# Wider VectorE column-address runs loaded in two parts, and filler matmuls that keep TensorE busy in the edge loop

A Trainium2 kernel in Tile, reviewed for correctness before it was run.

## The reference

~~~python
import numpy as np
import jax
import jax.numpy as jnp
def _softmax(x, axis=-1):
    return jax.nn.softmax(x, axis=axis)
def _gelu(x):
    return jax.nn.gelu(x, approximate=True)
def _silu(x):
    return jax.nn.silu(x)
def _sigmoid(x):
    return jax.nn.sigmoid(x)
def _layernorm(x, axis=-1, eps=1e-05):
    m = jnp.mean(x, axis=axis, keepdims=True)
    v = jnp.var(x, axis=axis, keepdims=True)
    return (x - m) / jnp.sqrt(v + eps)
def _scatter_add(tgt, idx, src, axis=0):
    return tgt.at[idx].add(src)
def _segment_sum(src, seg, n):
    return jax.ops.segment_sum(src, seg, n)
kernel_name = 'mk_gnn_resnorm_d1_gnn_r8_db2771'
def setup_inputs(seed: int=0):
    np.random.seed(seed)
    _w = jnp.asarray
    def _rec_inputs():
        import jax
        import jax.numpy as jnp
        _gk = jax.random.key(seed)
        x = -0.000202 + 1 * jax.random.normal(jax.random.fold_in(_gk, 1), (6250, 128), jnp.float32)
        _s = jax.random.randint(jax.random.fold_in(_gk, 2), (100000,), 0, 6250, jnp.int32)
        _d = jax.random.randint(jax.random.fold_in(_gk, 3), (100000,), 0, 6250, jnp.int32)
        _loop = jnp.arange(6250, dtype=jnp.int32)
        src = jnp.concatenate([_s, _d, _loop])
        dst = jnp.concatenate([_d, _s, _loop])
        _o = jnp.argsort(dst, stable=True)
        src = src[_o]
        dst = dst[_o]
        edge_attr_128 = -6.47781e-05 + 0.999943 * jax.random.normal(jax.random.fold_in(_gk, 11), (206250, 128), jnp.float32)
        return (x, src, dst, edge_attr_128)
    x, src, dst, edge_attr_128 = _rec_inputs()
    def _L0_gnn_setup():
        import jax, jax.numpy as jnp
        import numpy as np
        N_NODES = 6250
        N_EDGES = 200000
        DIM_H = 128
        N_HEADS = 8
        OUT_DIM = DIM_H // N_HEADS
        key = jax.random.key(seed)
        ks = jax.random.split(key, 7)
        scale = 1.0 / np.sqrt(DIM_H)
        return {'h': jax.random.normal(ks[0], (N_NODES, DIM_H), dtype=jnp.float32), 'edge_attr': jax.random.normal(ks[1], (N_EDGES, DIM_H), dtype=jnp.float32), 'WQ': jax.random.normal(ks[2], (DIM_H, DIM_H), dtype=jnp.float32) * scale, 'WK': jax.random.normal(ks[3], (DIM_H, DIM_H), dtype=jnp.float32) * scale, 'WV': jax.random.normal(ks[4], (DIM_H, DIM_H), dtype=jnp.float32) * scale, 'WE': jax.random.normal(ks[5], (DIM_H, DIM_H), dtype=jnp.float32) * scale, 'edge_index': jax.random.randint(ks[6], (2, N_EDGES), 0, N_NODES, dtype=jnp.int64)}
    _L0_gnn_all = _L0_gnn_setup()
    _L0_gnn_in = {k: v for k, v in _L0_gnn_all.items() if k in ('WQ', 'WK', 'WV', 'WE')}
    del _L0_gnn_all
    return {'x': x, 'src': src, 'dst': dst, 'edge_attr_128': edge_attr_128, 'L0_gnn_WQ': _L0_gnn_in['WQ'], 'L0_gnn_WK': _L0_gnn_in['WK'], 'L0_gnn_WV': _L0_gnn_in['WV'], 'L0_gnn_WE': _L0_gnn_in['WE']}
def reference(x, src, dst, edge_attr_128, L0_gnn_WQ, L0_gnn_WK, L0_gnn_WV, L0_gnn_WE):
    import jax
    import jax.numpy as jnp
    def _L0_gnn_ref(h, edge_attr, WQ, WK, WV, WE, edge_index):
        import jax, jax.numpy as jnp
        import numpy as np
        N_NODES = 6250
        N_EDGES = 200000
        DIM_H = 128
        N_HEADS = 8
        OUT_DIM = DIM_H // N_HEADS
        N = h.shape[0]
        H, D = (N_HEADS, OUT_DIM)
        Qh = (h @ WQ).reshape(N, H, D)
        Kh = (h @ WK).reshape(N, H, D)
        Vh = (h @ WV).reshape(N, H, D)
        Eh = (edge_attr @ WE).reshape(-1, H, D)
        src, dst = (edge_index[0], edge_index[1])
        inv_sqrt_d = 1.0 / np.sqrt(D).astype(np.float32)
        score = jnp.einsum('ehd,ehd,ehd->eh', Kh[src], Qh[dst], Eh) * inv_sqrt_d
        score = jnp.exp(jnp.clip(score, -5.0, 5.0))
        msg = Vh[src] * score[:, :, None]
        wV = jax.ops.segment_sum(msg, dst, num_segments=N)
        Z = jax.ops.segment_sum(score, dst, num_segments=N)
        h_out = wV / (Z[:, :, None] + 1e-06)
        return h_out.reshape(N, H * D)
    edge_index = jnp.stack([src, dst])
    x = _layernorm(x + _L0_gnn_ref(x, edge_attr_128, L0_gnn_WQ, L0_gnn_WK, L0_gnn_WV, L0_gnn_WE, edge_index), axis=-1)
    return x
_drawn_inputs = setup_inputs
def setup_inputs(seed=0):
    import zlib
    import numpy as np
    out = dict(_drawn_inputs(seed))
    spreads = {}
    factors = {}
    for name, (base, spread) in spreads.items():
        noise = np.random.default_rng([zlib.crc32(name.encode()), seed]).standard_normal(out[name].shape)
        drawn = base * np.exp(spread * noise) if base else spread * noise
        out[name] = jnp.asarray(drawn.astype(out[name].dtype))
    for name, factor in factors.items():
        out[name] = (out[name] * factor).astype(out[name].dtype)
    return out
~~~

## The kernel before

This version passed the check below.

Parts that the change does not touch are left out, as marked.

~~~python
from contextlib import ExitStack
import concourse.bass as bass
import concourse.tile as tile
from concourse import mybir
from concourse.bass import ds
from concourse._compat import with_exitstack
F32 = mybir.dt.float32
I32 = mybir.dt.int32
BF16 = mybir.dt.bfloat16
U8 = mybir.dt.uint8
AF = mybir.ActivationFunctionType
ALU = mybir.AluOpType
AX = mybir.AxisListType
P = 128
N, E, D, H, DH = 6250, 206250, 128, 8, 16
NT = (E + P - 1) // P
EPAD = NT * P
B = 4
G = 4
HW = 64
HALF = 16
DRIFT = 24
LEFT, RIGHT = 1, 1
XC = LEFT + N + RIGHT
MW = D + H
CH = 8
GB = 13
XB = 12
LOCK = XB + 6
STEP = 3
GLEAD = 2
OHB = 3
TAIL = 8
NX = 7
LAST = NT - TAIL
QL = N // P
HEAD = 132
NG = (NT + G - 1) // G
AHEAD = 2
EB = 6
SLAG = 2
WT = 8
RC = 16
NJ = (NT + WT - 1) // WT
QW = 42
QP = 3
QROWS = QP * QW
QLOOK = 3
QREG = 16
COL0 = 40
COLP = (11,5)
COLN = 16
COLV = 70
COLL = 8
ROWB = 44
ROWR = 6
ROWN = 16
ROWL = 3
ROWW = 320
RING = 4096
MR = 3 * WT + 2
QR = 5
SUMS = 8
XT_AT = RING + P
NB = (N + P - 1) // P
def cut_batches():
    out, t = [], 0
    while t < NT:
        k = B
        if t >= NT - TAIL:
            k = 2 if NT - t > 3 else 1
        out.append(range(t, t + k))
        t += k
    return out
def column_tiles():
    batches = cut_batches()
    at = (COL0 + k * COLP[0] // COLP[1] for k in range(len(batches)))
    return [batches[b][-1] for b in at if b < len(batches) and batches[b][-1] < NT - TAIL - 4 * B]
def col_runs(v):
    n = len(column_tiles()) * (P - COLV, COLV)[v]
    return -(-n // (COLN * P))
def column_runs(srcT, v):
    import numpy as np
    cols = srcT.reshape(NT, P)[column_tiles()]
    cols = (cols[:, :P - COLV], cols[:, P - COLV:])[v].ravel()
    runs = np.zeros((col_runs(v) * P, COLN), cols.dtype)
    runs.ravel()[:len(cols)] = cols
    return np.ascontiguousarray(runs.reshape(col_runs(v), P, COLN).transpose(1, 0, 2).reshape(P, -1))
def row_tiles():
    batches = cut_batches()
    at = (ROWB + k * P // ROWR for k in range(len(batches)))
    return [batches[b][B - 2] for b in at if b < len(batches) and batches[b][-1] < NT - TAIL - 4 * B]
def row_runs():
    return -(-len(row_tiles()) * P // (ROWN * P))
def row_numbers(srcT):
    import numpy as np
    rows = srcT.reshape(NT, P)[row_tiles()].ravel()
    runs = np.zeros((row_runs() * P, ROWN), rows.dtype)
    runs.ravel()[:len(rows)] = rows
    return np.ascontiguousarray(runs.reshape(row_runs(), P, ROWN).transpose(1, 0, 2).reshape(P, -1))
def pair_of(t):
    return (t // (2 * G), t // G % 2) if t < LAST else (NT, 1)
def pair_start(k):
    return (2 * k * G * N + NT // 2) // NT - DRIFT
def window_start(t):
    k, half = pair_of(t)
    return QL * P + HW if k == NT else pair_start(k) + HALF * half
def q_built(j):
    return min(NB, (j * N // NJ + 3 * P - 1) // P)
@with_exitstack
def edge_attention(ctx: ExitStack, tc: tile.TileContext, x, xT, srcT, srcA, srcV, srcR, dstT, dstB, dst0, bnd, loB, onB, onQ, eaT,
                   wq, wkv, we, out, kv, qtab, qs, relD, relO):
    nc = tc.nc
    cp = ctx.enter_context(tc.tile_pool(name="const", bufs=1))
    xz = cp.tile([P, XC, 2], F32, name="xz")
    xT_sb = xz[:, :, 0]
    C0 = min(NT, HEAD)
    src_sb = [cp.tile([P, C0], I32, name="src0"), cp.tile([P, max(1, NT - C0)], I32, name="src1")]
    nc.sync.dma_start(src_sb[0], srcT[:, :C0])
    wkv_sb = cp.tile([D, 2 * D], F32, name="wkv_sb")
    nc.scalar.dma_start(wkv_sb, wkv)
    wq_sb = cp.tile([D, D], F32, name="wq_sb")
    we_sb = cp.tile([D, D], F32, name="we_sb")
    nc.scalar.dma_start(we_sb, we)
    nc.scalar.dma_start(wq_sb, wq)
    steps5 = cp.tile([MR, WT * HW], BF16, name="steps5")
    steps_q = cp.tile([QR, QROWS], BF16, name="steps_q")
    nc.sync.dma_start(steps_q, onQ)
    nc.sync.dma_start(steps5, onB)
    ones = cp.tile([P, 1], F32, name="ones")
    nc.vector.memset(ones, 1.0)
    iota_f = cp.tile([P, P], F32, name="iota_f")
    shift = cp.tile([P, 3 * P], F32, name="shift")
    ident = cp.tile([P, P], F32, name="ident")
    onehots = [cp.tile([P, 2, B, P], F32, name=f"onehot{i}") for i in range(OHB)]
    cnt_i = cp.tile([1, 1], I32, name="cnt_i")
    batches = cut_batches()
    nbat = len(batches)
    col_batches = [t // B for t in column_tiles()]
    row_batches = [t // B for t in row_tiles()]
    row_at = cp.tile([P, row_runs(), ROWN], I32, name="row_at")
    kv_flat = kv.rearrange("n f -> (n f)")
    col_at = [cp.tile([P, col_runs(v), COLN], I32, name=f"col_at{v}") for v in range(2)]
    def src_col(t):
        return src_sb[0][:, t:t + 1] if t < C0 else src_sb[1][:, t - C0:t - C0 + 1]
    with ExitStack() as fast:
        ip = fast.enter_context(tc.tile_pool(name="init", bufs=1))
        ep = fast.enter_context(tc.tile_pool(name="edges", bufs=EB))
        cuts = [XC * i // NX for i in range(NX + 1)]
        for i, (a, b) in enumerate(zip(cuts, cuts[1:])):
            st = ep.tile([P, CH * P], F32, name="ea")
            nc.sync.dma_start(st[:, :b - a], xT[:, a:b])
            if i % 2:
                nc.vector.tensor_copy(xT_sb[:, a:b], st[:, :b - a])
            else:
                nc.scalar.copy(xT_sb[:, a:b], st[:, :b - a])
        lo_sb = ip.tile([P, 2, 2], I32, name="lo_sb")
        nc.scalar.dma_start(lo_sb, loB.rearrange("(g p) h -> p g h", p=P))
        io_i = ip.tile([P, 3 * P], I32, name="io_i")
        nc.gpsimd.iota(io_i, pattern=[[1, 3 * P]], base=-P, channel_multiplier=-1)
        io2 = ip.tile([P, P], I32, name="io2")
        nc.gpsimd.iota(io2, pattern=[[1, P]], base=0, channel_multiplier=0)
        nc.vector.tensor_scalar(shift[:HW], io_i[:HW], 0, None, op0=ALU.is_equal)
        nc.vector.tensor_scalar(shift[HW:], io_i[HW:], HALF - HW, None, op0=ALU.is_equal)
        nc.vector.tensor_scalar(ident, io_i[:, P:2 * P], 0, None, op0=ALU.is_equal)
        for h in range(2):
            for tl in onehots:
                nc.vector.memset(tl[:, h, :, HW - HW * h:P - HW * h], 0.0)
        nc.vector.tensor_copy(iota_f, io2)
        dB_sb = [ip.tile([P, WT * P], I32, name="dB_sb", bufs=1)]
        nc.scalar.dma_start(dB_sb[0][:min(P, NJ)], dstB[:min(P, NJ)])
        bnd_c = ip.tile([P, (NJ + P - 1) // P], I32, name="bnd_c")
        nc.scalar.dma_start(bnd_c, bnd[1:].rearrange("o (g p) -> p (o g)", p=P))
        starts = ip.tile([1, NJ], I32, name="starts")
        nc.scalar.dma_start(starts, dst0)
        bnd_r = ip.tile([1, NJ], I32, name="bnd_r")
# ... lines 177 to 179 left out
        third = ip.tile([P, 1], I32, name="third")
        nc.gpsimd.iota(third, pattern=[[0, 1]], base=0, channel_multiplier=21846)
        nc.vector.tensor_scalar(third, third, 16, None, op0=ALU.arith_shift_right)
        node = ip.tile([P, 1], F32, name="node")
        nc.vector.tensor_copy(node, third)
        cn = ip.tile([P, 16], F32, name="cn")
        nc.vector.memset(cn, 0.0)
        counts = []
        def count(rows, cl, vals, hi):
            nc.vector.tensor_scalar(cl, vals, 0.0, float(hi), op0=ALU.max, op1=ALU.min)
            nc.vector.tensor_tensor(cl, cl, vals, op=ALU.is_equal)
            nc.vector.tensor_reduce(cn[:rows, len(counts):len(counts) + 1], cl, axis=AX.X, op=ALU.add)
            counts.append(rows)
        def from_window(i):
            a, k = i * P, min(P, NJ - i * P)
            if i == len(dB_sb):
                dB_sb.append(ip.tile([P, WT * P], I32, name="dB_sb", bufs=1))
                nc.sync.dma_start(dB_sb[i][:k], dstB[a:a + k])
            yield
            d = dB_sb[i]
            w = ip.tile([P, 1], F32, name="wq0", bufs=2)
            nc.vector.tensor_tensor(w[:k], d[:k, :1], bnd_c[:k, i:i + 1], op=ALU.min)
            r = ip.tile([P, WT * P], BF16, name="relq", bufs=1)
            nc.vector.tensor_scalar(r[:k], d[:k], w[:k], None, op0=ALU.subtract)
            nc.sync.dma_start(relD[a:a + k, 0], r[:k])
            cl = ep.tile([P, CH * P], F32, name="ea")
            nc.vector.tensor_tensor(cl[:k], r[:k], r[:k], op=ALU.mult)
            r2 = ip.tile([P, WT * P], BF16, name="relq2", bufs=1)
# ... lines 208 to 210 left out
            v = ip.tile([P, WT * P], BF16, name="relv", bufs=1)
# ... lines 212 to 214 left out
            cl = ep.tile([P, CH * P], F32, name="ea")
            u = ip.tile([P, 2, WT * P], BF16, name="relo", bufs=1)
# ... lines 217 to 224 left out
            v = ip.tile([P, WT * P], BF16, name="relv", bufs=1)
            nc.vector.tensor_tensor(v[:k], cl[:k], u[:k, 1], op=ALU.subtract)
            nc.sync.dma_start(relO[a:a + k, 2], v[:k])
            for rel, hi in ((r, QW - 1), (u[:, 0], HW - 1)):
                yield
                cl = ep.tile([P, CH * P], F32, name="ea")
# ... lines 231 to 234 left out
        def count_inside():
            nc.vector.tensor_reduce(cn[:, :1], cn, axis=AX.X, op=ALU.add)
            pc = psT.tile([1, 1], F32, name="pc", tag="oT")
            nc.tensor.matmul(pc, cn[:, :1], ones, start=True, stop=True)
            nc.vector.tensor_copy(cnt_i, pc)
        gp = fast.enter_context(tc.tile_pool(name="gather", bufs=GB))
        wp = fast.enter_context(tc.tile_pool(name="work", bufs=3))
        rp = fast.enter_context(tc.tile_pool(name="rows", bufs=2))
        sp = fast.enter_context(tc.tile_pool(name="sums", bufs=7))
        psE = fast.enter_context(tc.tile_pool(name="psE", bufs=1, space=bass.MemoryType.PSUM))
        psQ = fast.enter_context(tc.tile_pool(name="psQ", bufs=1, space=bass.MemoryType.PSUM))
        psT = fast.enter_context(tc.tile_pool(name="psT", bufs=2, space=bass.MemoryType.PSUM))
        psA = fast.enter_context(tc.tile_pool(name="psA", bufs=2, space=bass.MemoryType.PSUM))
        psX = fast.enter_context(tc.tile_pool(name="psX", bufs=1, space=bass.MemoryType.PSUM))
        psM = fast.enter_context(tc.tile_pool(name="psM", bufs=1, space=bass.MemoryType.PSUM))
        rows5 = [cp.tile([MR, P], BF16, name=f"rows5{i}") for i in range(3)]
        for tl in rows5:
            nc.vector.memset(tl, 1.0)
        exp_p = psX.tile([P, B, H], F32, name="exp_p")
        def pair_bank(i, name, shape):
            pool, tag = ((psE, "eps"), (psT, "oT"), (psQ, "qps"), (psT, "oT"))[i % 4]
            return pool.tile(shape, F32, name=name, tag=tag)
        KB = 4
        def table(b0):
            st = ep.tile([P, CH * P], F32, name="ea").rearrange("p (k f) -> p k f", k=KB)
# ... lines 260 to 282 left out
        def q_rows(q):
            n = min(P, N - q * P)
            ps = psT.tile([P, D], F32, name="qrows", tag="oT")
            nc.tensor.matmul(ps[:n], xT_sb[:, LEFT + q * P:LEFT + q * P + n], wq_sb, start=True, stop=True)
            yield ps
            st = wp.tile([P, QP, D], BF16, name="qst", bufs=2)
            r1 = wp.tile([P, D], F32, name="qr1", bufs=2)
# ... lines 290 to 292 left out
            yield nc.vector.tensor_tensor(st[:n, 2, :], r1[:n], st[:n, 1, :], op=ALU.subtract)
            nc.sync.dma_start(qs[q * P * QP:(q * P + n) * QP].rearrange("(p s) f -> p s f", s=QP), st[:n])
            built.append(q)
        def build_q(until, now):
            while qwork or (now and len(built) < until):
                if not qwork:
                    qwork.append([q_rows(len(built)), 0])
                qwork[0][1] += 1
                if next(qwork[0][0], None) is None:
                    qwork.pop()
                if not now:
                    break
        def load_q(j):
            if j >= NJ or j in loaded:
                return
            if j % QREG == 0:
                regs[:] = nc.values_load_multi_w_load_instructions(
                    starts[0:1, j:min(NJ, j + QREG)], engines=(mybir.EngineType.SP,),
                    min_val=0, max_val=(N - QW) * QP,
                    skip_runtime_bounds_check_because="starts are bounded by bnd")[1]
            loaded[j] = wp.tile([QROWS, D], BF16, name="qw", bufs=QLOOK + 2)
            nc.sync.dma_start(loaded[j], qs[ds(regs[j % QREG], QROWS), :])
        rows_q = [cp.tile([QR, WT * P], BF16, name=f"rows_q{i}") for i in range(3)]
        for tl in rows_q:
            nc.vector.memset(tl, 1.0)
        def load_rel(c):
            if c < NJ and c not in rels:
                rels[c] = rows_q[c % 3]
                nc.sync.dma_start(rels[c][:3], relD[c])
        chunks, aggs, sums, st8, expanded = {}, {}, {}, {}, {}
        ohs, ohTs = {}, {}
        def load_chunk(c):
            if c in chunks or c * CH >= NT:
                return
            n = min(CH, NT - c * CH) * P
            tl = ep.tile([P, CH * P], F32, name="ea")
            nc.sync.dma_start(tl[:, :n], eaT[:, c * CH * P:c * CH * P + n])
            chunks[c] = tl
        def ea_tiles(t, n):
            load_chunk(t // CH)
            j = t % CH * P
            return chunks[t // CH][:, j:j + n * P]
        def lag(b):
            return max(STEP, 12 - (b - LOCK) // 32)
        col_tiles, xz_bytes = {}, xz.rearrange("p n z -> p (n z)").bitcast(U8)
        used = [0]
        copied, projected = [0, 0], []
        share = [P - COLV, COLV]
        ahead, read, at_hand = [[], []], [0, 0], [None, None]
        def addresses(v):
            while len(ahead[v]) < 2 and read[v] < len(col_batches) * share[v]:
                r = read[v] // COLN
                read[v] += COLN
                ahead[v].append(nc.values_load_multi_w_load_instructions(
                    col_at[v][r % P:r % P + 1, r // P],
                    engines=((mybir.EngineType.Activation, mybir.EngineType.DVE)[v],),
                    min_val=XT_AT + 8 * LEFT - 4, max_val=XT_AT + 8 * (LEFT + N - 1),
                    skip_runtime_bounds_check_because="edges name nodes")[1])
        def column(at, n, dt):
            at = at.with_bounds(min_val=XT_AT + 8 * LEFT - 4, max_val=XT_AT + 8 * (LEFT + N - 1),
                                guaranteed_mod_val=0, out_of_modulus=4)
            return xz_bytes[:, ds(at - XT_AT, n)].bitcast(dt)
        def due(b, v, part):
            n = int((b + part - 1 - COL0 + COLL) * COLP[1] * share[v] / COLP[0] + 1e-6) // (1 + v) * (1 + v)
            return min(n, len(col_batches) * share[v])
        def copy(v):
            c, (k, i) = copied[v] % COLN, divmod(copied[v], share[v])
            if c == 0:
                addresses(v)
                at_hand[v] = ahead[v].pop(0)
            copied[v] += 1 + v
            if k not in col_tiles:
                col_tiles[k] = wp.tile([P, P], F32, name="xcol", bufs=6)
            to, at = col_tiles[k], at_hand[v]
            if v:
                i += share[0]
                nc.vector.tensor_tensor(to.bitcast(I32)[:, i:i + 2], column(at[c], 8, I32),
                                        column(at[c + 1], 8, I32), op=ALU.bitwise_or)
            else:
                nc.scalar.copy(to[:, i:i + 1], column(at[c], 4, F32))
        def columns(b, part=1.0):
            while copied[0] < due(b, 0, part):
                copy(0)
        def run(b, part):
            left = due(b, 1, part) - copied[1]
            if left >= COLN // 2 or 0 < left == len(col_batches) * share[1] - copied[1]:
                for i in range(COLN // 2):
                    if i == COLN // 4:
                        yield
                    if copied[1] < len(col_batches) * share[1]:
                        copy(1)
        row_tile, row_done, row_reg = {}, [0], [None]
        row_total = len(row_batches) * P
        def load_single(b, part):
            due = min(int((b + part - ROWB + ROWL) * ROWR) + P, row_total)
            while row_done[0] < due:
                k, i = divmod(row_done[0], P)
                c = row_done[0] % ROWN
                if c == 0:
                    r = row_done[0] // ROWN
                    row_reg[0] = nc.values_load_multi_w_load_instructions(
                        row_at[r % P:r % P + 1, r // P], engines=(mybir.EngineType.SP,),
                        min_val=0, max_val=(N - 1) * 2 * D, skip_runtime_bounds_check_because="edges name nodes")[1]
                if k not in row_tile:
                    row_tile[k] = rp.tile([P, ROWW], F32, name="rowkv")
                nc.sync.dma_start(row_tile[k][i:i + 1, :2 * D + 1], kv_flat[ds(row_reg[0][c], 2 * D + 1)][None, :])
                row_done[0] += 1
        def place_rows(b):
            if b in row_batches:
                nc.scalar.copy(gathered[b][:, B - 2, :], row_tile.pop(row_batches.index(b))[:, :2 * D])
        def project_columns(b):
            if b not in col_batches:
                return
            g = gathered[b]
            k = col_batches.index(b)
            pk = psT.tile([P, 2 * D], F32, name="colkv", tag="oT")
            nc.tensor.matmul(pk, col_tiles.pop(k), wkv_sb, start=True, stop=True)
            projected.append((g, pk))
        def place_columns():
            while projected:
                g, pk = projected.pop()
                nc.scalar.copy(g[:, B - 1, :], pk)
        def gather(b, made=None):
            rows, f = (x, D) if b < XB else (kv[:N], 2 * D)
            g = gp.tile([P, B, 2 * D], F32, name="kvrows")
            for i, t in enumerate(batches[b]):
                if b in col_batches and i == B - 1 or b in row_batches and i == B - 2:
                    continue
                k = min(P, (E - t * P + 63) // 64 * 64)
                if k < P:
                    nc.vector.memset(g[k:, i, :], 0.0)
                ins = nc.gpsimd.indirect_dma_start(
                    out=g[:k, i, :f], out_offset=None, in_=rows,
                    in_offset=bass.IndirectOffsetOnAxis(ap=src_col(t)[:k], axis=0))
                if i == 0 and b >= LOCK:
                    made = expanded[b - lag(b)]
                if i == 0 and made is not None:
                    tc.add_manual_dep(ins.ins, made.ins.name,
                                      mybir.DependencyInfo(mybir.DependencyClass.Sync, mybir.DependencyReason.DATA),
                                      reason="gathers keep to TensorE's pace")
            return g
        def project(g, n):
            pt = psT.tile([P, B, P], F32, name="xtps", tag="oT")
            for i in range(n):
                nc.tensor.transpose(pt[:, i, :], g[:, i, :D], ident)
            xgT = wp.tile([P, B, P], F32, name="xgT", tag="kq", bufs=2)
            nc.scalar.copy(xgT[:, :n], pt[:, :n])
# ... lines 440 to 447 left out
        def load_rows(c):
            if c < NJ and c not in rows_in:
                rows_in.add(c)
                nc.sync.dma_start(rows5[c % 3][:3 * WT], relO[c].rearrange("r (t e) -> (r t) e", t=WT))
        marks, rows_in = {}, set()
        def stage_0(b):
# ... lines 454 to 456 left out
            m = psT.tile([P, 2 * B, HW], F32, name="marks", tag="oT")
            n_ = n if k == 1 else 2 * B
            i0 = t0 % WT
            nc.tensor.matmul(m[:, :n_].rearrange("p t w -> p (t w)"), rows5[t0 // WT % 3],
                             steps5[:, i0 * HW:(i0 + n_) * HW], start=True, stop=True)
            oh = onehots[used[0] % OHB]
            used[0] += 1
# ... lines 464 to 467 left out
        def mark(b):
            if b not in marks:
                return
            m, oh, h, n, k = marks.pop(b)
            base = oh[:, h, :n, HW * h:HW * h + HW]
            if k == 2:
                (p_, *dims) = [list(x) for x in base.ap]
                base = bass.AP(tensor=base.tensor, offset=base.offset, ap=[p_, [B * P + HW, 2], *dims])
                m = m.rearrange("p (k b) w -> p k b w", k=2)
            else:
                m = m[:, :n]
            nc.scalar.activation(base, m, AF.Relu)
        marks_t = {}
        def stage_0t(b):
            if b in marks_t or b in ohTs:
                return
            t0, n = batches[b][0], len(batches[b])
            m = psM.tile([QROWS, B * P], F32, name="marks_t")
            for i in range(0, n * P, WT * P - t0 % WT * P):
                e0 = (t0 * P + i) % (WT * P)
                w = min(n * P - i, WT * P - e0)
                nc.tensor.matmul(m[:, i:i + w], steps_q, rels[(t0 * P + i) // (WT * P)][:, e0:e0 + w], start=True, stop=True)
            marks_t[b] = m, n
        def mark_t(b):
            if b not in marks_t:
                return
            m, n = marks_t.pop(b)
            ohTs[b] = wp.tile([QROWS, B * P], BF16, name="onehotT", bufs=4)
            nc.scalar.activation(ohTs[b][:, :n * P], m[:, :n * P], AF.Relu)
        def stage_a(b, g):
            t0, n = batches[b][0], len(batches[b])
            if b < XB:
                project(g, n)
            ohT = ohTs.pop(b)
            pq = psQ.tile([P, B, D], F32, name="qps")
            for i in range(n):
                expanded[b] = nc.tensor.matmul(pq[:, i, :], ohT[:, i * P:i * P + P], loaded[t0 // WT],
                                               start=True, stop=True)
            pe = psE.tile([P, B, D], F32, name="eps")
            ea = ea_tiles(t0, n)
            for i in range(n):
                nc.tensor.matmul(pe[:, i, :], ea[:, i * P:i * P + P], we_sb, start=True, stop=True)
            st8[b] = [n, g, pq, pe]
        def products(b):
            n, g, pq, pe = st8[b]
            t0 = wp.tile([P, B, D], F32, name="kq", bufs=2)
            nc.vector.tensor_tensor(t0[:, :n], g[:, :n, :D], pq[:, :n], op=ALU.mult)
            yield
            nc.vector.tensor_tensor(t0[:, :n], t0[:, :n], pe[:, :n], op=ALU.mult)
            st8[b] = [n, g, t0]
        def scores(b):
            n, g, t0 = st8[b]
            sc = wp.tile([P, B, H], F32, name="sc")
# ... lines 521 to 525 left out
        def weigh(b):
            n, g, sc = st8[b]
            nc.scalar.activation(exp_p[:, :n], sc[:, :n], AF.Exp, scale=0.25)
            m = wp.tile([P, B, MW], F32, name="msg")
            nc.scalar.activation(m[:, :n, D:], sc[:, :n], AF.Exp, scale=0.25)
            st8[b] = [n, g, m]
        def windows(q):
            return [(k, pair_start(k) - q * P) for k in range(min(NT, LAST + 2 * G - 1) // (2 * G))
                    if -HW - HALF < pair_start(k) - q * P < P]
        def add_windows(ps, q, first, stop):
            parts = windows(q)
            for i, (k, s) in enumerate(parts):
                nc.tensor.matmul(ps, shift[:, P - s:2 * P - s], sums[k // 2][:, k % 2],
                                 start=first and i == 0, stop=stop and i == len(parts) - 1)
        fins = {}
        def finish(q):
            ps = psT.tile([P, MW], F32, name="finps", tag="oT")
            add_windows(ps, q, True, True)
            if q % 2 == 0:
                fins[q] = sp.tile([P, 2, MW], F32, name="fin", bufs=2)
            fin = fins[q - q % 2]
            nc.scalar.copy(fin[:, q % 2], ps)
            if q % 2:
                q -= 1
                pending.append(layernorm(nc, sp, fins.pop(q), xbs.pop(q), out, q, 2, stores))
        def messages(b):
            n, g, m = st8[b]
# ... lines 553 to 556 left out
        def stage_c(b):
            (n, g, m), oh = st8.pop(b), ohs.pop(b)
            for i in range(n):
                t = batches[b][i]
                k, half = pair_of(t)
                q = t * N // NT // P
                if q % 2 == 0 and q < NB and q not in loaded_x:
                    loaded_x.add(q)
                    xbs[q] = load_x(nc, sp, x, q, min(2, NB - q))
                final = k == NT
                u = k if final else k // 2
                first = u not in aggs
                if first:
                    aggs[u] = psA.tile([P, 2, MW], F32, name="agg")
                    if final:
                        add_windows(aggs[u][:, 0], QL, True, False)
                tail = k == NT if t == NT - 1 else pair_of(t + 1)[0] != k
                nc.tensor.matmul(aggs[u][:, 0 if final else k % 2], oh[:, i, :], m[:, i, :],
                                 start=not final and t % (2 * G) == 0, stop=tail)
                if tail and final:
                    norms.extend(late + pending)
                    late.clear()
                    pending.clear()
                    while norms:
                        fill()
                    norms.append(layernorm(nc, sp, aggs.pop(u)[:, :1], xbs.pop(QL), out, QL, 1, stores))
                elif tail and (k % 2 == 1 or t == LAST - 1):
                    sums[u] = sp.tile([P, 2, MW], F32, name="sum", bufs=SUMS)
                    nc.scalar.copy(sums[u][:, :k % 2 + 1], aggs.pop(u)[:, :k % 2 + 1])
                    while len(finished) < QL and all(v // 2 <= u for v, _ in windows(len(finished))):
                        ready.append(len(finished))
                        finished.append(u)
        gathered = {b: gather(b) for b in range(2)}
        for b0 in range(0, NB, KB):
# ... lines 591 to 594 left out
            if b0 == 2 * KB:
                load_chunk(0)
            for b in range(len(gathered), min(XB, nbat)):
                if (b - 2 if b < 5 else b) * KB > b0:
                    break
                gathered[b] = gather(b, made=made)
        assert len(gathered) == min(XB, nbat)
        window = from_window(0)
        for _ in range(5):
            next(window)
        build_q(q_built(QLOOK + 2), True)
        nc.sync.dma_start(row_at, srcR.rearrange("p (r c) -> p r c", c=ROWN))
        nc.vector.tensor_scalar(row_at, row_at, 2 * D, None, op0=ALU.mult)
        for v in range(2):
            nc.sync.dma_start(col_at[v], (srcA, srcV)[v].rearrange("p (r c) -> p r c", c=COLN))
            nc.vector.tensor_scalar(col_at[v], col_at[v], 8, XT_AT + 8 * LEFT, op0=ALU.mult, op1=ALU.add)
        odd = col_at[1].rearrange("p r (c z) -> p (r c) z", z=2)[:, :, 1]
        nc.vector.tensor_scalar(odd, odd, 4, None, op0=ALU.subtract)
        load_rel(0)
        load_rel(1)
        load_rows(0)
        load_rows(1)
        for j in range(QLOOK):
            load_q(j)
        def fill(rows=True):
            if qwork and rows and (qwork[0][1] >= 3 or not manual):
                build_q(0, False)
            elif norms and next(norms[0], None) is None:
                norms.pop(0)
        held, late = [], []
        for b in range(nbat + 4):
            on = b < nbat
            if b >= XB and not manual:
                manual.append(fast.enter_context(tc.manual_schedule()))
            held += [(b + SLAG, store) for store in stores]
            stores.clear()
            if held and (held[0][0] <= b or b >= nbat):
                held.pop(0)[1]()
            if b < nbat:
                load_chunk(batches[b][0] // CH + EB - 3)
                if batches[b][0] % WT == 0:
                    load_rows(batches[b][0] // WT + 1)
                    load_rel(batches[b][0] // WT + 2)
                load_q(batches[b][0] // WT + QLOOK)
                g = gathered.pop(b)
                if b == min(XB, nbat - 1):
                    late_loads()
                if b in (12, 13):
                    next(window, None)
                if b == 14:
                    for _ in window:
                        pass
                    window = from_window(1) if NJ > P else iter(())
                    next(window, None)
                if b >= 100 and b % 4 == 0:
                    next(window, None)
                if b == 0:
                    for u in range(min(2, nbat)):
                        stage_0t(u)
                        mark_t(u)
                stage_a(b, g)
                if b + GLEAD < nbat and b + GLEAD not in gathered:
                    gathered[b + GLEAD] = gather(b + GLEAD)
            norms.extend(late)
            late[:] = pending
            pending.clear()
            if b >= nbat:
                norms.extend(late)
                late.clear()
            made = products(b - 1) if 0 <= b - 1 < nbat else iter(())
            summed = scores(b - 2) if 0 <= b - 2 < nbat else iter(())
            if on and b >= XB:
                load_single(b, 0.5)
            next(made, None)
            for _ in run(b, 0.5) if on else ():
                fill(False)
            fill(False)
            next(made, None)
            next(summed, None)
            for _ in run(b, 1.0) if on else ():
                fill()
            fill()
            fill()
            next(summed, None)
            if 0 <= b - 3 < nbat:
                messages(b - 3)
            while qwork and b > XB and qwork[0][1] < 3:
                build_q(0, False)
            if 0 <= b - 1 < nbat:
                stage_0(b - 1)
            if b + 2 < nbat:
                stage_0t(b + 2)
            mark(b - 1)
            if b + 2 < nbat:
                mark_t(b + 2)
            if 0 <= b - 2 < nbat:
                weigh(b - 2)
            place_columns()
            if b < nbat:
                columns(b)
            for _ in range(len(ready) if b >= nbat - 2 else 1):
                if ready:
                    finish(ready.pop(0))
            if b == min(160, nbat):
                count_inside()
            if 0 <= b - 3 < nbat:
                stage_c(b - 3)
            if b < nbat:
                load_single(b, 1.0)
                project_columns(b + GLEAD)
                place_rows(b + GLEAD)
                build_q(q_built(min(NJ - 1, batches[b][0] // WT + QLOOK + 2)), True)
                if not qwork and len(built) < q_built(
                        min(NJ - 1, batches[min(nbat - 1, b + 3)][0] // WT + QLOOK + 2)):
                    qwork.append([q_rows(len(built)), 1])
                    next(qwork[0][0])
            if b == min(180, nbat + 1):
                inside = nc.values_load(cnt_i[0:1, 0:1], min_val=0, max_val=2 * EPAD,
                                        skip_runtime_bounds_check_because="two counts of EPAD edges")
        assert not ready and len(finished) == QL
        norms.extend(late + pending)
        while norms:
            fill()
        for store in [f for _, f in held] + stores:
# ... lines 719 to 722 left out
def any_order(ctx, tc, x, xT_sb, srcT, dstT, eaT, wq_sb, we_sb, iota_f, out, kv, qtab):
    nc = tc.nc
    ap = ctx.enter_context(tc.tile_pool(name="any", bufs=1))
    lp = ctx.enter_context(tc.tile_pool(name="anyl", bufs=2))
    ps1 = ctx.enter_context(tc.tile_pool(name="anyps", bufs=2, space=bass.MemoryType.PSUM))
    for b in range(NB):
        n = min(P, N - b * P)
        ps = ps1.tile([P, D], F32, name="qtps")
        nc.tensor.matmul(ps[:n], xT_sb[:, LEFT + b * P:LEFT + b * P + n], wq_sb, start=True, stop=True)
        st = lp.tile([P, D], F32, name="qts")
        nc.scalar.copy(st[:n], ps[:n])
        nc.sync.dma_start(qtab[b * P:b * P + n], st[:n])
    acc = ap.tile([P, NB, MW], F32, name="acc")
    nc.vector.memset(acc, 0.0)
    with tc.For_i(0, NT, 1) as t:
        ea = lp.tile([P, P], F32, name="aea")
        nc.sync.dma_start(ea, eaT[:, ds(t * P, P)])
        si = lp.tile([P, 1], I32, name="asi")
        nc.sync.dma_start(si, srcT[:, ds(t, 1)])
        di = lp.tile([P, 1], I32, name="adi")
        nc.sync.dma_start(di, dstT[:, ds(t, 1)])
        df = lp.tile([P, 1], F32, name="adf")
        nc.vector.tensor_copy(df, di)
        qi = lp.tile([P, 1], I32, name="aqi")
        nc.vector.tensor_scalar(qi, df, 0.0, None, op0=ALU.max)
        g = lp.tile([P, 2 * D], F32, name="ag")
        nc.gpsimd.indirect_dma_start(out=g[:], out_offset=None, in_=kv,
                                     in_offset=bass.IndirectOffsetOnAxis(ap=si[:, 0:1], axis=0))
        gq = lp.tile([P, D], F32, name="agq")
        nc.gpsimd.indirect_dma_start(out=gq[:], out_offset=None, in_=qtab,
                                     in_offset=bass.IndirectOffsetOnAxis(ap=qi[:, 0:1], axis=0))
        pe = ps1.tile([P, D], F32, name="aeps")
        nc.tensor.matmul(pe, ea, we_sb, start=True, stop=True)
        nc.vector.tensor_tensor(gq, gq, g[:, :D], op=ALU.mult)
        nc.vector.tensor_tensor(gq, gq, pe, op=ALU.mult)
        sc = lp.tile([P, H], F32, name="asc")
        nc.vector.tensor_reduce(sc, gq.rearrange("p (h d) -> p h d", h=H), axis=AX.X, op=ALU.add)
        nc.vector.tensor_scalar(sc, sc, -20.0, 20.0, op0=ALU.max, op1=ALU.min)
        m = lp.tile([P, MW], F32, name="amsg")
# ... lines 762 to 765 left out
        dq = lp.tile([P, NB], F32, name="adq")
        nc.vector.tensor_scalar(dq, iota_f[:, :NB], -float(P), df, op0=ALU.mult, op1=ALU.add)
        oh = lp.tile([P, NB, P], F32, name="aoh", bufs=1)
        nc.vector.tensor_tensor(oh, iota_f[:, None, :].to_broadcast([P, NB, P]),
                                dq[:, :, None].to_broadcast([P, NB, P]), op=ALU.is_equal)
        for b0 in range(0, NB, 3):
            k = min(3, NB - b0)
            pa = ps1.tile([P, 3, MW], F32, name="aagg")
# ... lines 774 to 781 left out
def load_x(nc, sp, x, q, k):
    n = min(P, N - q * P)
    xb = sp.tile([P, k, D], F32, name="xb", bufs=2)
    nc.sync.dma_start(xb[:n], x[q * P:q * P + (k - 1) * P + n].rearrange("(b p) f -> p b f", p=n))
    return xb
def layernorm(nc, sp, agg, xb, out, q, k, stores):
    n = min(P, N - q * P)
    def new(name, *w):
        return sp.tile([P, k, *w], F32, name=name, bufs=2)
# ... lines 791 to 834 left out
def kernel(x, src, dst, edge_attr_128, L0_gnn_WQ, L0_gnn_WK, L0_gnn_WV, L0_gnn_WE):
# ... lines 836 to 871 left out
    args = {k: nc.dram_tensor(k, a.shape, mybir.dt.from_np(a.dtype), kind="ExternalInput").ap()
            for k, a in arrays.items()}
    args["out"] = nc.dram_tensor("out", (N, D), F32, kind="ExternalOutput").ap()
    args["kv"] = nc.dram_tensor("kv", (N + 1, 2 * D), F32, kind="Internal").ap()
    args["qs"] = nc.dram_tensor("qs", (N * QP, D), BF16, kind="Internal").ap()
    args["relO"] = nc.dram_tensor("relO", (NJ, 3, WT * P), BF16, kind="Internal").ap()
    args["relD"] = nc.dram_tensor("relD", (NJ, 3, WT * P), BF16, kind="Internal").ap()
    args["qtab"] = nc.dram_tensor("qtab", (N, D), F32, kind="Internal").ap()
# ... lines 880 to 884 left out
~~~

## The change

The VectorE share of the column copies now works in runs of 32 addresses instead of 16. Each run loads 24 addresses at its start and the last 8 halfway through, with no run held ahead. ScalarE keeps its runs of 16 with one prefetched. From batch `XB` on, each batch that finds an aggregation bank open also issues small BF16 matmuls from `ident` and `shift` into the unused columns of that bank, so that TensorE idles less and its clock stays up. The aggregation tile is widened to a whole PSUM bank to hold that scratch area.

~~~diff
--- before.py
+++ after.py
@@ -48,9 +48,10 @@
 QLOOK = 3
 QREG = 16
 COL0 = 40
 COLP = (11,5)
-COLN = 16
+COLN = (16, 32)
+COLF = 24
 COLV = 70
 COLL = 8
 ROWB = 44
 ROWR = 6
@@ -77,16 +78,16 @@
     at = (COL0 + k * COLP[0] // COLP[1] for k in range(len(batches)))
     return [batches[b][-1] for b in at if b < len(batches) and batches[b][-1] < NT - TAIL - 4 * B]
 def col_runs(v):
     n = len(column_tiles()) * (P - COLV, COLV)[v]
-    return -(-n // (COLN * P))
+    return -(-n // (COLN[v] * P))
 def column_runs(srcT, v):
     import numpy as np
     cols = srcT.reshape(NT, P)[column_tiles()]
     cols = (cols[:, :P - COLV], cols[:, P - COLV:])[v].ravel()
-    runs = np.zeros((col_runs(v) * P, COLN), cols.dtype)
+    runs = np.zeros((col_runs(v) * P, COLN[v]), cols.dtype)
     runs.ravel()[:len(cols)] = cols
-    return np.ascontiguousarray(runs.reshape(col_runs(v), P, COLN).transpose(1, 0, 2).reshape(P, -1))
+    return np.ascontiguousarray(runs.reshape(col_runs(v), P, COLN[v]).transpose(1, 0, 2).reshape(P, -1))
 def row_tiles():
     batches = cut_batches()
     at = (ROWB + k * P // ROWR for k in range(len(batches)))
     return [batches[b][B - 2] for b in at if b < len(batches) and batches[b][-1] < NT - TAIL - 4 * B]
@@ -139,9 +140,9 @@
     col_batches = [t // B for t in column_tiles()]
     row_batches = [t // B for t in row_tiles()]
     row_at = cp.tile([P, row_runs(), ROWN], I32, name="row_at")
     kv_flat = kv.rearrange("n f -> (n f)")
-    col_at = [cp.tile([P, col_runs(v), COLN], I32, name=f"col_at{v}") for v in range(2)]
+    col_at = [cp.tile([P, col_runs(v), COLN[v]], I32, name=f"col_at{v}") for v in range(2)]
     def src_col(t):
         return src_sb[0][:, t:t + 1] if t < C0 else src_sb[1][:, t - C0:t - C0 + 1]
     with ExitStack() as fast:
         ip = fast.enter_context(tc.tile_pool(name="init", bufs=1))
@@ -337,30 +338,33 @@
         col_tiles, xz_bytes = {}, xz.rearrange("p n z -> p (n z)").bitcast(U8)
         used = [0]
         copied, projected = [0, 0], []
         share = [P - COLV, COLV]
-        ahead, read, at_hand = [[], []], [0, 0], [None, None]
-        def addresses(v):
-            while len(ahead[v]) < 2 and read[v] < len(col_batches) * share[v]:
-                r = read[v] // COLN
-                read[v] += COLN
-                ahead[v].append(nc.values_load_multi_w_load_instructions(
-                    col_at[v][r % P:r % P + 1, r // P],
-                    engines=((mybir.EngineType.Activation, mybir.EngineType.DVE)[v],),
-                    min_val=XT_AT + 8 * LEFT - 4, max_val=XT_AT + 8 * (LEFT + N - 1),
-                    skip_runtime_bounds_check_because="edges name nodes")[1])
+        ahead, read, at_hand = [], [0], [None, None]
+        def addresses(v, r, a, n):
+            return nc.values_load_multi_w_load_instructions(
+                col_at[v][r % P:r % P + 1, r // P, a:n],
+                engines=((mybir.EngineType.Activation, mybir.EngineType.DVE)[v],),
+                min_val=XT_AT + 8 * LEFT - 4, max_val=XT_AT + 8 * (LEFT + N - 1),
+                skip_runtime_bounds_check_because="edges name nodes")[1]
+        def more_addresses():
+            while len(ahead) < 2 and read[0] < len(col_batches) * share[0]:
+                ahead.append(addresses(0, read[0] // COLN[0], 0, COLN[0]))
+                read[0] += COLN[0]
         def column(at, n, dt):
             at = at.with_bounds(min_val=XT_AT + 8 * LEFT - 4, max_val=XT_AT + 8 * (LEFT + N - 1),
                                 guaranteed_mod_val=0, out_of_modulus=4)
             return xz_bytes[:, ds(at - XT_AT, n)].bitcast(dt)
         def due(b, v, part):
             n = int((b + part - 1 - COL0 + COLL) * COLP[1] * share[v] / COLP[0] + 1e-6) // (1 + v) * (1 + v)
             return min(n, len(col_batches) * share[v])
         def copy(v):
-            c, (k, i) = copied[v] % COLN, divmod(copied[v], share[v])
-            if c == 0:
-                addresses(v)
-                at_hand[v] = ahead[v].pop(0)
+            c, (k, i) = copied[v] % COLN[v], divmod(copied[v], share[v])
+            if c == 0 and v:
+                at_hand[1] = list(addresses(1, copied[1] // COLN[1], 0, COLF))
+            elif c == 0:
+                more_addresses()
+                at_hand[0] = ahead.pop(0)
             copied[v] += 1 + v
             if k not in col_tiles:
                 col_tiles[k] = wp.tile([P, P], F32, name="xcol", bufs=6)
             to, at = col_tiles[k], at_hand[v]
@@ -373,12 +377,16 @@
         def columns(b, part=1.0):
             while copied[0] < due(b, 0, part):
                 copy(0)
         def run(b, part):
-            left = due(b, 1, part) - copied[1]
-            if left >= COLN // 2 or 0 < left == len(col_batches) * share[1] - copied[1]:
-                for i in range(COLN // 2):
-                    if i == COLN // 4:
+            left, half = due(b, 1, part) - copied[1], COLN[1] // 2
+            if copied[1] % COLN[1] != (half if part < 1 else 0):
+                return
+            if left >= half // 2 or 0 < left == len(col_batches) * share[1] - copied[1]:
+                if part < 1:
+                    at_hand[1] += addresses(1, copied[1] // COLN[1], COLF, COLN[1])
+                for i in range(half // 2):
+                    if i == half // 4:
                         yield
                     if copied[1] < len(col_batches) * share[1]:
                         copy(1)
         row_tile, row_done, row_reg = {}, [0], [None]
@@ -502,8 +510,10 @@
             pq = psQ.tile([P, B, D], F32, name="qps")
             for i in range(n):
                 expanded[b] = nc.tensor.matmul(pq[:, i, :], ohT[:, i * P:i * P + P], loaded[t0 // WT],
                                                start=True, stop=True)
+            if b >= XB:
+                keep_clock()
             pe = psE.tile([P, B, D], F32, name="eps")
             ea = ea_tiles(t0, n)
             for i in range(n):
                 nc.tensor.matmul(pe[:, i, :], ea[:, i * P:i * P + P], we_sb, start=True, stop=True)
@@ -536,9 +546,16 @@
             parts = windows(q)
             for i, (k, s) in enumerate(parts):
                 nc.tensor.matmul(ps, shift[:, P - s:2 * P - s], sums[k // 2][:, k % 2],
                                  start=first and i == 0, stop=stop and i == len(parts) - 1)
-        fins = {}
+        fins, banks = {}, {}
+        def keep_clock():
+            for u in aggs:
+                for _ in range(2):
+                    nc.tensor.matmul(banks[u][:, 2 * MW:], ident.bitcast(BF16)[:, :P],
+                                     shift.bitcast(BF16)[:, :512 - 2 * MW], start=False, stop=False,
+                                     skip_group_check=True)
+                break
         def finish(q):
             ps = psT.tile([P, MW], F32, name="finps", tag="oT")
             add_windows(ps, q, True, True)
             if q % 2 == 0:
@@ -566,9 +583,10 @@
                 final = k == NT
                 u = k if final else k // 2
                 first = u not in aggs
                 if first:
-                    aggs[u] = psA.tile([P, 2, MW], F32, name="agg")
+                    banks[u] = psA.tile([P, 512], F32, name="agg")
+                    aggs[u] = banks[u][:, :2 * MW].rearrange("p (k w) -> p k w", k=2)
                     if final:
                         add_windows(aggs[u][:, 0], QL, True, False)
                 tail = k == NT if t == NT - 1 else pair_of(t + 1)[0] != k
                 nc.tensor.matmul(aggs[u][:, 0 if final else k % 2], oh[:, i, :], m[:, i, :],
@@ -605,9 +623,9 @@
         build_q(q_built(QLOOK + 2), True)
         nc.sync.dma_start(row_at, srcR.rearrange("p (r c) -> p r c", c=ROWN))
         nc.vector.tensor_scalar(row_at, row_at, 2 * D, None, op0=ALU.mult)
         for v in range(2):
-            nc.sync.dma_start(col_at[v], (srcA, srcV)[v].rearrange("p (r c) -> p r c", c=COLN))
+            nc.sync.dma_start(col_at[v], (srcA, srcV)[v].rearrange("p (r c) -> p r c", c=COLN[v]))
             nc.vector.tensor_scalar(col_at[v], col_at[v], 8, XT_AT + 8 * LEFT, op0=ALU.mult, op1=ALU.add)
         odd = col_at[1].rearrange("p r (c z) -> p (r c) z", z=2)[:, :, 1]
         nc.vector.tensor_scalar(odd, odd, 4, None, op0=ALU.subtract)
         load_rel(0)
@@ -697,8 +715,10 @@
                     finish(ready.pop(0))
             if b == min(160, nbat):
                 count_inside()
             if 0 <= b - 3 < nbat:
+                if XB <= b < nbat:
+                    keep_clock()
                 stage_c(b - 3)
             if b < nbat:
                 load_single(b, 1.0)
                 project_columns(b + GLEAD)
~~~

## The check

The check is the build for the chip, then a run in the instruction-level simulator with its race detector on. The run must end, and the outputs must be finite and agree with the reference within bounds. The ways it can end:

A. it passes
B. a data race: two accesses to the same memory (SBUF, PSUM or DRAM) that nothing orders, a PSUM bank conflict among them
C. a semaphore race: a wait that different increments can meet, or an increment or clear that is not ordered with a wait and can change what the wait sees
D. deadlock or hang: instructions wait on each other for ever, whether the build finds the cycle, the simulator stops, or the run times out
E. NaN or inf turns up in an output or on the way
F. wrong values: finite, but they differ from the reference by more than the check allows
G. a read of memory that was never written or still holds another tile's data, or an access out of bounds
H. the build refuses the kernel: no space, an operand or instruction that the hardware rules do not allow, or a check of the builder such as low-precision accumulation
I. the chip stops the program with an error

## The review, before the run

**Filler matmuls: PSUM contents.** `banks[u]` is `[P, 512]` F32, exactly 2 KiB. The pools still total 1+1+2+2+1+1 = 8 banks. `aggs[u]` covers columns 0–271 and the filler writes 272–511, which is 240 columns and matches `shift.bitcast(BF16)[:, :512 - 2 * MW]`. The halves of F32 0.0 and 1.0, read as BF16, are only 0 and 1, so the filler stays finite.

The filler uses `start=False`, so the written-bits decide whether it adds or overwrites. `u` enters `aggs` only in `stage_c`. A `start=True` matmul over 128 partitions follows there at once, either at `t % (2 * G) == 0` or through `add_windows(..., True, False)`. The Trainium skill's PSUM page says such a matmul clears the bits of the whole bank in every quadrant it writes. The first filler therefore overwrites unwritten or old bytes instead of adding to them.

The second half's `start=True` clears the bits again and leaves data alone. The filler sets bits only on its own columns, so it cannot disturb an open sum. `skip_group_check=True` covers fillers issued between one half's `stop` and the next half's `start`.

**Filler matmuls: ordering.** ScalarE reads the bank at `aggs.pop(u)[:, :k % 2 + 1]`. The pop removes `u` before any later `keep_clock()`, which then finds nothing or the next tile in the other `psA` slot. Earlier fillers precede the tail matmul on TensorE, and the copy waits for that matmul. The slot is released only after every access to the tile, fillers included. The final group is popped at `b = 408` and read only after that, past both filler sites, which stop at `b < nbat = 406`. No bank is shared by two engines at once.

**VectorE runs: indices.** NT = 1612, and there are 163 column tiles and 163·70 = 11410 VectorE columns. `col_runs(1)` is 3, so `col_at[1]` is `[P, 3, 32]`, the same 384 bytes per partition as before. The host transpose and the `r % P, r // P` indexing agree. The `odd` view still splits an even count.

A run at part 1.0 starts at `c == 0`, loads 24 and copies 16. A run at part 0.5 starts at `c == 16`, appends addresses 24–31 and copies 16. The list exists before `+=`, and the largest index is 31. With instruction liveness about 24 registers are live, against 32 before.

**VectorE runs: deadlines.** Demand is 70·5/11 = 31.82 columns per batch and supply is 32. The new alternation means a refused 0.5 call also forfeits that batch's 1.0 call.
- The first copy comes at b=33, part 1.0, and the total is 16 + 32(b−33) after each batch.
- At b=165, part 0.5, `left` is 4214−4208 = 6, so the whole batch is skipped. Tile 58 is projected there and needs 4130; 4208 are done.
- At b=341 the same happens with 9808 done. Tile 138 needs 9730.
- After b=391, 11408 are done. At b=392, part 0.5, the remaining 2 satisfy `0 < left == total - copied`, and 11408 % 32 = 16 admits the call. The last projection is at b=394.

Every `xcol` tile is complete before `project_columns` reads it. About four tiles are live against `bufs=6`.

**Other points checked.**
- `run` may return without yielding. That drops a few `fill` calls, but at least three remain per batch, and layernorm work arrives about once in 17 batches.
- The ScalarE path through `more_addresses` is equivalent to the old code.
- `ident` and `shift` are written long before batch 12 and never change.
- `keep_clock` and `banks` are bound before the batch loop runs.

**Least trust.** The 24-value register load is the least certain place, because no earlier load had more than 16 values and no line shows the builder's limit. The next is the simulator's treatment of a `start=False` write onto columns whose bits were cleared only by a neighbour's `start=True`.

A 82%, B 3%, C 1%, D 2%, E 2%, F 1%, G 3%, H 5%, I 1%

Forecast: A.

## The result

The version passed the check. It also gave the right result on a Trainium2 chip.

## Why

No earlier try and no run with a part left out is shown. The reasons below come from the code, and the pass and the chip result agree with them.

**Filler matmuls and the open sums.** `aggs[u] = banks[u][:, :2 * MW]` holds columns 0–271 and the filler writes `banks[u][:, 2 * MW:]`, columns 272–511. No shown line reads the filler columns. The filler carries `start=False`, so it clears no written-bits, and the bits it sets lie only on its own columns. Had it carried `start=True`, the bank-wide clear would have made the next message matmul overwrite its partial sum, giving wrong values (not run).

A tile enters `aggs` in `stage_c`, and a starting matmul follows at once: `start=not final and t % (2 * G) == 0`, or `add_windows(aggs[u][:, 0], QL, True, False)`. That clear makes the first filler overwrite. The second half's start clears the bits of the finished first half but leaves its data in place. The operands are F32 zeros and ones read as BF16, whose halves are only 0 and 1.

**Fillers and the ScalarE reader.** `keep_clock` walks `aggs`. The evacuation uses `aggs.pop(u)` in the same `stage_c` call as the tail matmul, so no filler to that tile is issued after the tail. Earlier fillers precede the tail on TensorE, and the copy depends on the tail. An ordinary group has 16 tiles, or four batches, so it is open across three trip boundaries and then gone. The last one, tiles 1600–1603, opens and closes within one `stage_c` call.

Walking `banks` instead, whose entries are never removed, would have kept writing a tile already handed to ScalarE, and so kept its slot from being released (not run). The final group opens in `stage_c(401)` at b = 404 and is popped at b = 408, before it is read. `XB <= b < nbat` and the `b < nbat` guard around `stage_a` end the fillers at b = 405.

**Space.** The old tile was already padded to a bank, so `[P, 512]` costs nothing more. The pools come to 1+1+2+2+1+1 = 8 banks.

**Address runs.** A run of 32 loads values 0–23 in `copy` when `c == 0`, and values 24–31 in `run` before its second 16 copies. The gate `copied[1] % COLN[1] != (half if part < 1 else 0)` ties the first half to part 1.0 and the second to part 0.5. Without it, the build would already stop at b = 33, part 0.5, where 14 columns are due and `at_hand[1]` is still `None` at the `+=`. A part-1.0 call at residue 16 would copy with only 24 addresses in hand and index past the list (neither run). Pairs never straddle tiles, since 70 is even.

**Deadlines.** There are 163 column tiles and 11410 VectorE columns. Copies total 16 + 32(b − 33) after trip b until all of b = 165 is skipped: part 0.5 has six columns due where eight are needed, and the gate then refuses part 1.0. All of b = 341 is skipped in the same way.

While columns remain to be copied, the tightest tile is the one after each skip. Tile 59 is projected at b = 167 with 4272 columns done and 4200 needed. Tile 139 is projected at b = 343 with 9872 done and 9800 needed. The margin is 72 columns both times. The last two columns go through at b = 392 by `0 < left == len(col_batches) * share[1] - copied[1]`, before the last projection at b = 394. A run twice as long with the same lead would cut this margin, and a tile projected too early would be read with unwritten columns (not run).

**Not settled.** The pass shows that the builder accepts a 24-value load. It does not show what the filler columns hold, since no shown line reads them, nor whether the fillers keep the clock up. The left-out lines are not judged.

## On a chip

A simulator pass leaves open whether silicon's `start=True` clear spares the data and leaves the neighbouring columns ready to be overwritten. The Trainium skill's PSUM page reports this as measured on trn2, and the right result on a chip agrees with it for the columns that are read. Whether the fillers hold the faster clock rests on nothing shown, because no timing is given.

## The review in hindsight

The forecast was right. Two steps decided it. One showed that the filler's `start=False` writes touch only columns 272–511 of a bank whose group has already started, and that "The pop removes `u` before any later `keep_clock()`". The other counted the alternating runs to the end, including the skipped trips and the last two columns.

The deadline check has one small flaw. It tested tiles 58 and 138, which are projected on the skipped trips with 78 columns to spare. The tiles after them, 59 and 139, have only 72. The conclusion stands, but the sentence "Every `xcol` tile is complete" was drawn from points that are not the tightest.

The place named as least certain, the 24-value register load, is settled by the pass. The second, the written-bits on the filler columns, is settled only as far as no check objected.

## What to carry to other kernels

When filler or scratch matmuls share a PSUM bank with an open accumulation, check three things: the columns are disjoint, the filler never carries the start flag, and a starting matmul over the same quadrants comes before it. Check also that the filler's target is dropped no later than the point where another engine reads the bank. When a paced producer gains a gate that can refuse a trip, count production against need at the refused trip and at the next consumer after it, through to the leftover items at the end.
